# A change to a kernel

A Trainium2 kernel in raw Bass. Each change is traced through the code before it is run; then its result is given, and at the end why.

## The inputs

The reference program's inputs, by name, type and shape:

~~~text
x: float32 [3125, 128]
src: int32 [103125]
dst: int32 [103125]
edge_type_1000: int32 [103125]
edge_type_32: int32 [103125]
edge_type_8: int32 [103125]
edge_weight: float32 [103125]
node_type_16: int32 [3125]
L0_gnn_dual_layer: float32 [1000, 256]
L0_gnn_conv_w: float32 [256, 1]
L0_gnn_conv_b: float32 [1]
L1_gnn_W1: float32 [128, 256]
L1_gnn_b1: float32 [256]
L1_gnn_W2: float32 [256, 128]
L1_gnn_b2: float32 [128]
L2_gnn_rel_emb: float32 [8, 128, 128]
L3_gnn_Wk: float32 [2, 16, 128, 128]
L3_gnn_Wq: float32 [2, 16, 128, 128]
L3_gnn_Wv: float32 [2, 16, 128, 128]
L3_gnn_Wa: float32 [2, 16, 128, 128]
L3_gnn_Watt: float32 [2, 8, 32, 16, 16]
L3_gnn_Wmsg: float32 [2, 8, 32, 16, 16]
L3_gnn_pri: float32 [2, 8, 32]
L3_gnn_skip: float32 [2, 16]
L3_gnn_ln_g: float32 [2, 128]
L3_gnn_ln_b: float32 [2, 128]
L3_gnn_ff_w: float32 [128, 128]
L3_gnn_ff_b: float32 [128]
~~~

## The kernel

This version passes the check below. Parts that the changes do not touch are left out, as marked.

~~~python
from contextlib import ExitStack
import numpy as np
import concourse.bass as bass
from concourse import mybir
F32, BF16, I32, U32 = mybir.dt.float32, mybir.dt.bfloat16, mybir.dt.int32, mybir.dt.uint32
ALU = mybir.AluOpType
ACT = mybir.ActivationFunctionType
AX_X = mybir.AxisListType.X
P = 128
N_NODES, D, N_EDGES = 3125, 128, 103125
NT = -(-N_NODES // P)
N_PAD = NT * P
N_REL, HID = 1000, 256
R8, R16, R32, HEADS, HS, LAYERS = 8, 16, 32, 8, 16, 2
RH = -(-N_REL // P)
EC = -(-N_EDGES // P)
EG = 13
EI = EC // (2 * EG)
assert EC == 2 * EG * EI
GC = 8
NCH = -(-((N_EDGES + NT * (P - 1)) // P + 1) // (2 * GC)) * 2 * GC
IT = NCH // (2 * GC)
NSLOT = NCH * P
RD, RS = 5, 3
BIG = float(2.0 ** 100)
# ... lines 26 to 29 left out
    def sb(self, name, shape, dt=F32):
        return self.ctx.enter_context(self.nc.sbuf_tensor(f"{self.name}_{name}", shape, dt))
    def ps(self, name, shape, dt=F32):
        return self.ctx.enter_context(self.nc.psum_tensor(f"{self.name}_{name}", shape, dt))
    def sem(self, name):
        s = self.nc.alloc_semaphore(f"{self.name}_{name}")
        self.sems.append(s)
        return s
# ... lines 38 to 47 left out
        self.eng, self.sem, self.n = eng, sem, 0
    def link(self, ins):
        self.n += 1
        ins.then_inc(self.sem, 1)
        self.eng.wait_ge(self.sem, self.n)
# ... lines 53 to 65 left out
def later(count):
    return not (isinstance(count, int) and count == 0)
def load_tiles(nc, eng_type, tile_of, g, n):
    _, tiles = nc.values_load_multi_w_load_instructions(
        tile_of[0:1, bass.ds(g * GC, n)], engines=[eng_type], min_val=0, max_val=NT - 1,
        skip_runtime_bounds_check_because="a count of tiles that start at the chunk or before, less one")
    return list(tiles)
def wide(ap, n):
    return ap.unsqueeze(2).broadcast_to([ap.shape[0], ap.shape[1], n])
def over(ap, n):
    return ap.unsqueeze(1).broadcast_to([ap.shape[0], n, ap.shape[1]])
# ... lines 77 to 81 left out
            def _(pool):
                nc.gpsimd.iota(S.iota_row[:], [[1, P]], base=0, channel_multiplier=0,
                               allow_small_or_imprecise_dtypes=True).then_inc(s_iota, 1)
                nc.gpsimd.iota(S.iota_part[:], [[1, 1]], base=0, channel_multiplier=1,
                               allow_small_or_imprecise_dtypes=True).then_inc(s_iota, 1)
            @block.sync
            def _(sp):
                sp.dma_start(S.x[:], x.rearrange("(a p) d -> p a d", p=P)).then_inc(s_load, 16)
                sp.wait_ge(s_load, 16)
# ... lines 91 to 103 left out
    W = EG * P
# ... lines 105 to 110 left out
        table = ph.sb("table", [P, RH])
# ... lines 112 to 122 left out
        s_row = [ph.sem(f"row{k}") for k in range(2)]
        s_low = [ph.sem(f"low{k}") for k in range(2)]
        s_hot = [ph.sem(f"hot{k}") for k in range(2)]
# ... lines 126 to 199 left out
            def _(act):
                act.wait_ge(s_dve, 20)
                nc.scalar.activation(S.dinv[:], S.dinv[:], ACT.Sqrt).then_inc(s_zero, 1)
# ... lines 203 to 222 left out
def phase_rank(nc, S, name, tile, slot, tile_of):
    NB = NT + 1
# ... lines 225 to 232 left out
        last = ph.sb("last", [P, NB])
        start = ph.sb("start", [P, NB])
        tiles_i = ph.sb("tiles_i", [NT, 1], I32)
        tiles = ph.sb("tiles", [NT, 1])
        first = ph.sb("first", [NT, 1])
        chunk_no = ph.sb("chunk_no", [NT, NCH])
        past = ph.sb("past", [NT, NCH])
        ps = ph.ps("ps", [P, 512])
        ps_t = ph.ps("ps_t", [P, 512])
# ... lines 242 to 245 left out
            def _(pool):
                nc.gpsimd.iota(chunk_no[:], [[1, NCH]], base=0, channel_multiplier=0,
                               allow_small_or_imprecise_dtypes=True).then_inc(s_io, 1)
# ... lines 249 to 309 left out
        s_fill, s_init, s_go = ph.sem("fill"), ph.sem("init"), ph.sem("go")
# ... lines 311 to 347 left out
def phase_max(nc, S, name, records, tile_of):
    with Phase(nc, name) as ph:
        hot = ph.sb("hot", [P, 2, GC, P], BF16)
        miss = ph.sb("miss", [P, 2, GC, P], BF16)
        part = ph.sb("part", [P, NCH, 3], BF16)
        rest = ph.sb("rest", [P, NCH, 1])
        parts_t = ph.sb("parts_t", [3, 2, GC * P], BF16)
        top = ph.sb("top", [P, 2, GC])
        ps_m = ph.ps("m", [P, 2, 1024])
        ps_p = ph.ps("p", [3, 2, GC * P])
        s_hot, s_miss, s_pt, s_cp, s_full, s_read = ([ph.sem(f"{n}{k}") for k in range(2)]
                                                     for n in ("hot", "miss", "pt", "cp", "full", "read"))
        s_split, s_up = ph.sem("split"), ph.sem("up")
        fields = records[:].bitcast(F32)
        with nc.Block() as block:
# ... lines 363 to 405 left out
            def _(pe):
# ... lines 407 to 417 left out
                def _(i, first, last):
                    for k in range(2):
# ... lines 420 to 422 left out
                        pe.wait_ge(s_cp[k], i + 1)
# ... lines 424 to 426 left out
                        for b in range(2):
                            bank = ps_m[:, k, b * 512:(b + 1) * 512]
                            nc.tensor.matmul(bank, S.sel1[:], parts_t[:, k, b * 512:(b + 1) * 512], start=True, stop=False,
                                             skip_group_check=True)
                            for c in range(4):
# ... lines 432 to 575 stand in the diff
        key = ph.sb("key", [P, NCH])
        key_wide = ph.sb("key_wide", [P, 2, GC, P])
# ... lines 578 to 586 left out
        s_wide, s_row, s_below, s_count, s_rank, s_move, s_moved, s_back = (
            [ph.sem(f"{n}{k}") for k in range(2)] for n in ("wide", "row", "below", "count", "rank", "move", "moved", "back"))
# ... lines 589 to 670 left out
def phase_segments(nc, S, rec):
    fields = rec[:].bitcast(F32)
    BLOCKS = [(b, min(P, NCH - b * P)) for b in range(-(-NCH // P))]
    NB, GB = len(BLOCKS), P // GC
    NG = NCH // GC
    with Phase(nc, "segments") as ph:
        row = ph.sb("row", [P, NB, P])
# ... lines 678 to 683 left out
        s_iota, s_dve, s_tr, s_cp, s_pick, s_out, s_end = (ph.sem(n) for n in ("iota", "dve", "tr", "cp", "pick", "out", "end"))
        with nc.Block() as block:
            @block.gpsimd
            def _(pool):
                nc.gpsimd.iota(gap[:], [[-GC, GB], [-1, GC], [0, HEADS]], base=0, channel_multiplier=1,
                               allow_small_or_imprecise_dtypes=True).then_inc(s_iota, 1)
# ... lines 690 to 708 left out
            def _(act):
                act.wait_ge(s_dve, 1)
                act.wait_ge(s_tr, 1)
                for b, n in BLOCKS:
                    cp = nc.scalar.copy(row[0:n, b, :], ps_a[0:n, b // 4, b % 4, :])
# ... lines 714 to 717 left out
                for m in range(NG // 4):
                    act.wait_ge(s_pick, m + 1)
                    nc.scalar.copy(S.reset[:, m * 4:m * 4 + 4, :].rearrange("p g e -> p (g e)"), ps_p[:, m % 2, :]).then_inc(s_out, 1)
            @block.vector
            def _(dve):
                ch = Chain(dve, s_dve)
                ch.link(nc.vector.memset(row[:], 0.0))
                dve.wait_ge(s_cp, 1)
                ch.link(nc.vector.tensor_tensor(ends[:, :, 0:P - 1], row[:, :, 0:P - 1], row[:, :, 1:P], ALU.not_equal))
                ch.link(nc.vector.tensor_scalar(starts[:, :, 1:P], ends[:, :, 0:P - 1], -BIG, None, ALU.mult))
                ch.link(nc.vector.memset(starts[:, :, 0:1], -BIG))
# ... lines 729 to 752 stand in the diff
                @each(pool, IT)
                def _(i):
                    for k in range(2):
                        if later(i):
                            pool.wait_ge(s_score[k], i)
                        nc.gpsimd.tensor_copy(index[:, k, :], records[:, bass.ds((i * 2 + k) * GC, GC), field]).then_inc(s_ix, 1)
                        pool.wait_ge(s_ix, i * 2 + k + 1)
                        pool.sem_inc(s_go, 1)
# ... lines 761 to 766 stand in the diff
                    if later(n):
# ... lines 768 to 773 stand in the diff
                                                 ps_s[:, 0:P], -BIG, ALU.add, ALU.max).then_inc(s_scan, 1)
                def find(g, k, n):
                    dve.wait_ge(s_tb, g + 1)
                    if later(n):
                        dve.wait_ge(s_sel[k], n)
# ... lines 779 to 814 stand in the diff
                        nc.vector.tensor_reduce(score[:, k].rearrange(flat), ring[:, k].rearrange("p c (h d) -> p (c h) d", d=HS),
# ... lines 816 to 861 stand in the diff
                    if later(g):
                        pe.wait_ge(s_found, g)
                    pe.sem_inc(s_step, 1)
# ... lines 865 to 876 stand in the diff
                    tiles = load_tiles(nc, mybir.EngineType.PE, tile_of, i * 2 + 1, GC if last else 2 * GC)
                    for k in range(2):
                        g = i * 2 + k
                        before = not (first and not k)
                        if before:
                            turn_back(g - 1, 1 - k)
                        pe.wait_ge(s_score[k], i + 1)
                        if later(g):
                            pe.wait_ge(s_scan, g)
                        pe.sem_inc(s_step, 1)
                        nc.tensor.transpose(ps_s[:, 0:P], score[:, k].rearrange(flat), S.ident[:]).then_inc(s_ts, 1)
                        if before:
                            select(g - 1, 1 - k, i - 1 + k)
                        if not (last and k):
# ... lines 891 to 896 stand in the diff
        ps = ph.ps("ps", [P, 2, 512])
        s_tr, s_cp = ph.sem("tr"), ph.sem("cp")
        with nc.Block() as block:
            @block.tensor
            def _(pe):
                for g, tiles in enumerate(GROUPS):
                    if g >= 2:
                        pe.wait_ge(s_cp, g - 1)
# ... lines 905 to 908 left out
            def _(act):
                for g, tiles in enumerate(GROUPS):
                    act.wait_ge(s_tr, g + 1)
                    n = len(tiles) * P
                    nc.scalar.copy(target[:, g * 512:g * 512 + n], ps[:, g % 2, 0:n]).then_inc(s_cp, 1)
def phase_expand(nc, S, name, source_t, matrix, table):
    C = matrix.shape[1]
    U, TI, RING = C // 512, 5, 5
    rows = table.rearrange("(a p t) d -> a p (t d)", p=P, a=NT)
# ... lines 918 to 920 left out
        ps = ph.ps("ps", [P, RING, 512])
        s_left = ph.sem("left")
        s_mm, s_ev, s_wr = ([ph.sem(f"{n}{r}") for r in range(RING)] for n in ("mm", "ev", "wr"))
# ... lines 924 to 941 left out
            def _(act):
                @each(act, NT // TI)
                def _(i):
                    for u in range(1, TI * U, 2):
                        evacuate(act, nc.scalar.copy, i, u)
# ... lines 947 to 973 left out
        only = ph.sb("only", [P, R16, P])
        ps = [ph.ps(f"ps{o}", [P, 512]) for o in range(n_out)]
        s_in, s_ev = ph.sem("in"), ph.sem("ev")
        s_only, s_mm = ([ph.sem(f"{n}{k}") for k in range(2)] for n in ("only", "mm"))
        with nc.Block() as block:
            @block.sync
            def _(sp):
                sp.dma_start(types[:], node_type.partition_broadcast(P)).then_inc(s_in, 16)
                for o, weight in enumerate(weights):
                    sp.dma_start(w[:, o], weight.rearrange("t d o -> d t o")).then_inc(s_in, 16)
# ... lines 984 to 1013 left out
                def _(a):
                    act.wait_ge(s_mm[1], a + 1)
                    for o, (target, _, function) in enumerate(outs):
                        nc.scalar.activation(target[:, bass.ds(a * P, P)], ps[o][:, 0:P], function).then_inc(s_ev, 1)
def phase_heads(nc, S, name, matrix, weight, pri=None):
# ... lines 1019 to 1043 left out
        s_dve, s_wr = ph.sem("dve"), ph.sem("wr")
        with nc.Block() as block:
            @block.vector
            def _(dve):
                nc.vector.tensor_tensor(target[:], source[:], wide(S.dinv[:], D), ALU.mult).then_inc(s_dve, 1)
            @block.sync
            def _(sp):
                sp.wait_ge(s_dve, 1)
                sp.dma_start(table.rearrange("(a p) d -> p a d", p=P), target[:]).then_inc(s_wr, 16)
                sp.wait_ge(s_wr, 16)
# ... lines 1054 to 1061 left out
        ps_o = ph.ps("o", [P, 512])
# ... lines 1063 to 1065 left out
            def _(sp):
                sp.dma_start(w1[:], W1).then_inc(s_in, 16)
                sp.dma_start(w2[:], W2.rearrange("(h p) o -> p h o", p=P)).then_inc(s_in, 16)
                for h in range(HB):
                    sp.dma_start(bias[:, h:h + 1], b1[h * P:(h + 1) * P].unsqueeze(1)).then_inc(s_in, 16)
# ... lines 1071 to 1097 left out
            def _(dve):
                @each(dve, NT)
                def _(a):
                    dve.wait_ge(s_o, a + 1)
                    nc.vector.tensor_copy(target[:, bass.ds(a, 1), :], ps_o[:, 0:D].unsqueeze(1)).then_inc(s_ev, 1)
# ... lines 1103 to 1115 left out
def phase_norm(nc, S, name, prepare, out, loads=(), finish=None, bias=None, alpha=None):
# ... lines 1117 to 1119 left out
        ph.s_root, ph.s_alpha = ph.sem("root"), ph.sem("alpha")
# ... lines 1121 to 1124 left out
                def _(sp):
                    for target, source in loads:
                        sp.dma_start(target, source).then_inc(s_in, 16)
# ... lines 1128 to 1143 left out
def phase_output(nc, S, source_t, weight, bias, out):
# ... lines 1145 to 1148 left out
        ps = ph.ps("ps", [P, 2, 512])
# ... lines 1150 to 1152 left out
            def _(sp):
                sp.dma_start(w[:], weight).then_inc(s_in, 16)
                sp.dma_start(b[:], bias.partition_broadcast(P)).then_inc(s_in, 16)
# ... lines 1156 to 1175 left out
    with Phase(nc, "store") as ph:
        s_wr = ph.sem("wr")
        with nc.Block() as block:
            @block.sync
            def _(sp):
                full = N_NODES // P
                sp.dma_start(out[0:full * P, :].rearrange("(a p) d -> p a d", p=P), S.x[:, 0:full, :]).then_inc(s_wr, 16)
                sp.dma_start(out[full * P:N_NODES, :], S.x[0:N_NODES - full * P, full, :]).then_inc(s_wr, 16)
                sp.wait_ge(s_wr, 32)
class Arrays:
    pass
def gnn_program(nc, A, out):
    S = Arrays()
    main = ExitStack()
    def sb(scope, name, shape, dt=F32):
        return scope.enter_context(nc.sbuf_tensor(name, shape, dt))
# ... lines 1192 to 1197 stand in the diff
    with main:
        S.iota_row, S.iota_part = sb(main, "iota_row", [P, P]), sb(main, "iota_part", [P, 1])
        S.ident, S.before, S.ones = sb(main, "ident", [P, P]), sb(main, "before", [P, P]), sb(main, "ones", [P, P])
        S.ident4_bf, S.eps = sb(main, "ident4_bf", [P, 4, P], BF16), sb(main, "eps", [P, 1])
        S.sel1 = sb(main, "sel1", [3, P], BF16)
        S.x, S.h = sb(main, "x", [P, NT, D]), sb(main, "h", [P, NT, D])
        S.acc = sb(main, "acc", [P, NT, D + HEADS])
        S.dinv, S.var = sb(main, "dinv", [P, NT]), sb(main, "var", [P, NT])
        S.mx = sb(main, "mx", [P, NT, HEADS])
        rec_d, tile_d = sb(main, "rec_d", [P, NCH, RD], I32), sb(main, "tile_d", [1, NCH], I32)
        phase_constants(nc, S, A["x"], A["node_type"])
        with ExitStack() as first:
            rec_s, tile_s = sb(first, "rec_s", [P, NCH, RS], I32), sb(first, "tile_s", [1, NCH], I32)
            with ExitStack() as edges:
# ... lines 1212 to 1221 left out
                phase_scatter(nc, S, "scat_d", S.slot,
                              (lambda c: S.raw[:, 2, c], lambda c: S.dst_b[:, c].bitcast(I32), lambda c: S.weight[:, c].bitcast(I32),
                               lambda c: S.row8[:, c], lambda c: S.row32[:, c]),
# ... lines 1225 to 1231 stand in the diff
            ch.link(nc.vector.reciprocal(total[:], total[:]))
            ch.link(nc.vector.tensor_tensor(y[:], S.acc[:, :, 0:D], wide(total[:], D), ALU.mult))
            ch.link(nc.vector.scalar_tensor_tensor(out=y[:], in0=y[:], scalar=0.0, in1=S.x[:], op0=ALU.max, op1=ALU.add))
            ch.link(nc.vector.reciprocal(S.dinv[:], S.dinv[:]))
        phase_norm(nc, S, "norm0", after_attention, S.x)
# ... lines 1237 to 1242 stand in the diff
            bias = sb(gcn, "b2", [P, D])
            phase_scaled_table(nc, S, "table1", S.x, t, rows)
# ... lines 1245 to 1249 left out
                    def _(dve):
                        ch = Chain(dve, s_dve)
                        ch.link(nc.vector.tensor_tensor(t[:], t[:], S.acc[:, :, 0:D], ALU.add))
                        ch.link(nc.vector.tensor_tensor(t[:], t[:], wide(S.dinv[:], D), ALU.mult))
# ... lines 1254 to 1270 left out
                    def _(sp):
                        sp.dma_start(matrix[:].rearrange("p (t o) -> p t o", t=R8), A["rel_emb"].rearrange("t d o -> d t o")).then_inc(s_in, 16)
                        sp.wait_ge(s_in, 16)
# ... lines 1274 to 1279 left out
        for layer in range(LAYERS):
            old = S.x if layer == 0 else S.h
            with ExitStack() as hgt:
                q = sb(hgt, f"q{layer}", [P, NT, D])
                with ExitStack() as pre:
# ... lines 1285 to 1291 left out
                    phase_heads(nc, S, f"att{layer}", matrix, A["Watt"][layer], A["pri"][layer])
                    phase_expand(nc, S, f"expk{layer}", kt, matrix, k_rows)
# ... lines 1294 to 1301 stand in the diff
                with Phase(nc, f"hag_{layer}") as ph:
                    s_dve = ph.sem("dve")
# ... lines 1304 to 1371 left out
    A = {n[3:]: nc.dram_tensor(n, a.shape, mybir.dt.from_np(a.dtype), kind="ExternalInput").ap() for n, a in arrays.items()}
# ... lines 1373 to 1376 left out
~~~

## The check

Each version is built for the chip and then run in the instruction-level simulator with its race detector on. The run must end, and the outputs must be finite and agree with the reference within bounds. A version can fail by a data race, a semaphore race, a deadlock, NaN or inf, wrong values, a read of memory that it has not written, or a refusal by the build. The simulator fills memory that was never written with NaN and refuses most reads of bytes that still belong to an earlier tile.

## Change 1, to the kernel above

~~~diff
--- before.py
+++ after.py
@@ -432,144 +432,6 @@
                                 mm = nc.tensor.matmul(bank[:, c * P:(c + 1) * P], miss[:, k, b * 4 + c, :], S.ident4_bf[:, 0, :],
                                                       start=False, stop=(c == 3), skip_group_check=True)
                         mm.then_inc(s_full[k], 1)
-def phase_sum(nc, S, name, H, records, tile_of, table, field, weight=False):
-    W = D + H
-    with Phase(nc, name) as ph:
-        ring = ph.sb("ring", [P, 2, GC, D])
-        index = ph.sb("index", [P, 2, GC], U32)
-        hot = ph.sb("hot", [P, 2, GC, P])
-        ps_o = ph.ps("o", [P, 2, 2, 2, 256])
-        s_gath, s_hot, s_val = ([ph.sem(f"{n}{k}") for k in range(2)] for n in ("gath", "hot", "val"))
-        s_full = [[ph.sem(f"full{k}{h}") for h in range(2)] for k in range(2)]
-        s_add = [ph.sem(f"add{h}") for h in range(2)]
-        s_ix, s_init, s_go = ph.sem("ix"), ph.sem("init"), ph.sem("go")
-        if H:
-            hot_t = ph.sb("hot_t", [P, 2, GC, P])
-            dist = ph.sb("dist", [P, 2, GC, H])
-            wt = ph.sb("wt", [P, 2, GC, H])
-            ps_t = ph.ps("t", [P, 512])
-            ps_e = ph.ps("e", [P, 512])
-            s_tr, s_tc, s_me, s_dist, s_exp = (ph.sem(n) for n in ("tr", "tc", "me", "dist", "exp"))
-        fields = records[:].bitcast(F32)
-        with nc.Block() as block:
-            @block.gpsimd
-            def _(pool):
-                @each(pool, IT)
-                def _(i):
-                    for k in range(2):
-                        if later(i):
-                            pool.wait_ge(s_full[k][1], i)
-                        nc.gpsimd.tensor_copy(index[:, k, :], records[:, bass.ds((i * 2 + k) * GC, GC), field]).then_inc(s_ix, 1)
-                        pool.wait_ge(s_ix, i * 2 + k + 1)
-                        pool.sem_inc(s_go, 1)
-                        for c in range(GC):
-                            pool.indirect_dma_start(ring[:, k, c, :], None, table,
-                                                    bass.IndirectOffsetOnAxis(ap=index[:, k, c:c + 1], axis=0)).then_inc(s_gath[k], 16)
-            @block.vector
-            def _(dve):
-                def one_hot(g, k, n):
-                    if later(n):
-                        dve.wait_ge(s_full[k][1], n)
-                    nc.vector.tensor_tensor(hot[:, k], over(S.iota_row[:], GC), wide(fields[:, bass.ds(g * GC, GC), 1], P),
-                                            ALU.is_equal).then_inc(s_hot[k], 1)
-                def distance(g, k):
-                    dve.wait_ge(s_me, g + 1)
-                    nc.vector.tensor_tensor(dist[:, k], S.score_of[:, bass.ds(g * GC, GC), 0:H],
-                                            ps_e[:, 0:GC * H].rearrange("p (c h) -> p c h", h=H),
-                                            ALU.subtract).then_inc(s_dist, 1)
-                def add_up(g, k, n, tiles):
-                    for h in range(2):
-                        dve.wait_ge(s_full[k][h], n + 1)
-                        for c in range(4):
-                            a = S.acc[:, bass.ds(tiles[h * 4 + c], 1), 0:W]
-                            nc.vector.tensor_tensor(a, a, ps_o[:, h, c // 2, c % 2:c % 2 + 1, 0:W], ALU.add).then_inc(s_add[h], 1)
-                            dve.wait_ge(s_add[h], g * 4 + c + 1)
-                nc.vector.memset(S.acc[:], 0.0).then_inc(s_init, 1)
-                dve.wait_ge(s_init, 1)
-                one_hot(0, 0, 0)
-                if H:
-                    distance(0, 0)
-                @both_ends(dve, IT)
-                def _(i, first, last):
-                    if first:
-                        tiles = [None] * GC + load_tiles(nc, mybir.EngineType.DVE, tile_of, 0, GC)
-                    else:
-                        tiles = load_tiles(nc, mybir.EngineType.DVE, tile_of, i * 2 - 1, 2 * GC)
-                    for k in range(2):
-                        g = i * 2 + k
-                        if not (last and k):
-                            one_hot(g + 1, 1 - k, i + k)
-                        if not (first and not k):
-                            add_up(g - 1, 1 - k, i - 1 + k, tiles[k * GC:(k + 1) * GC])
-                        if H and not (last and k):
-                            distance(g + 1, 1 - k)
-                        if H:
-                            dve.wait_ge(s_exp, g + 1)
-                            dve.wait_ge(s_gath[k], (i + 1) * (GC * 16))
-                            rows = ring[:, k].rearrange("p c (h d) -> p (c h) d", h=H)
-                            nc.vector.tensor_tensor(rows, rows, wide(wt[:, k].rearrange("p c h -> p (c h)"), D // H),
-                                                    ALU.mult).then_inc(s_val[k], 1)
-                        elif weight:
-                            dve.wait_ge(s_gath[k], (i + 1) * (GC * 16))
-                            nc.vector.tensor_tensor(ring[:, k], ring[:, k], wide(fields[:, bass.ds(g * GC, GC), 2], D),
-                                                    ALU.mult).then_inc(s_val[k], 1)
-                add_up(2 * IT - 1, 1, IT - 1, load_tiles(nc, mybir.EngineType.DVE, tile_of, 2 * IT - 1, GC))
-            if H:
-                @block.scalar
-                def _(act):
-                    @each(act, IT)
-                    def _(i):
-                        for k in range(2):
-                            g = i * 2 + k
-                            if later(i):
-                                act.wait_ge(s_full[k][1], i)
-                            for h in range(2):
-                                act.wait_ge(s_tr, g * 2 + h + 1)
-                                nc.scalar.copy(hot_t[:, k, h * 4:h * 4 + 4, :].rearrange("p c e -> p (c e)"), ps_t[:]).then_inc(s_tc, 1)
-                            act.wait_ge(s_dist, g + 1)
-                            nc.scalar.activation(wt[:, k], dist[:, k], ACT.Exp).then_inc(s_exp, 1)
-            @block.tensor
-            def _(pe):
-                def largest(g, k, n, tiles):
-                    pe.wait_ge(s_hot[k], n + 1)
-                    for h in range(2):
-                        if later(g * 2 + h):
-                            pe.wait_ge(s_tc, g * 2 + h)
-                        for c in range(4):
-                            mm = nc.tensor.transpose(ps_t[:, c * P:(c + 1) * P], hot[:, k, h * 4 + c, :], S.ident[:])
-                        mm.then_inc(s_tr, 1)
-                    pe.wait_ge(s_tc, g * 2 + 2)
-                    if later(g):
-                        pe.wait_ge(s_dist, g)
-                    for c in range(GC):
-                        mm = nc.tensor.matmul(ps_e[:, c * H:(c + 1) * H], hot_t[:, k, c, :],
-                                              S.mx[:, bass.ds(tiles[c], 1), 0:H].rearrange("p a h -> p (a h)"),
-                                              start=True, stop=True)
-                    mm.then_inc(s_me, 1)
-                if H:
-                    largest(0, 0, 0, load_tiles(nc, mybir.EngineType.PE, tile_of, 0, GC))
-                @both_ends(pe, IT)
-                def _(i, first, last):
-                    if H:
-                        tiles = load_tiles(nc, mybir.EngineType.PE, tile_of, i * 2 + 1, GC if last else 2 * GC)
-                    for k in range(2):
-                        g = i * 2 + k
-                        if H and not (last and k):
-                            largest(g + 1, 1 - k, i + k, tiles[k * GC:(k + 1) * GC])
-                        pe.wait_ge(s_hot[k], i + 1)
-                        if H or weight:
-                            pe.wait_ge(s_val[k], i + 1)
-                        else:
-                            pe.wait_ge(s_gath[k], (i + 1) * (GC * 16))
-                        for h in range(2):
-                            if later(g):
-                                pe.wait_ge(s_add[h], g * 4)
-                            for c in range(4):
-                                o = ps_o[:, h, c // 2, c % 2, :]
-                                mm = nc.tensor.matmul(o[:, 0:D], hot[:, k, h * 4 + c, :], ring[:, k, h * 4 + c, :], start=True, stop=True)
-                                if H:
-                                    mm = nc.tensor.matmul(o[:, D:W], hot[:, k, h * 4 + c, :], wt[:, k, h * 4 + c, :], start=True, stop=True)
-                            mm.then_inc(s_full[k][h], 1)
 def phase_order(nc, S, rec):
     fields = rec[:].bitcast(F32)
     with Phase(nc, "order") as ph:
@@ -729,24 +591,60 @@
                 ch.link(nc.vector.memset(ends[:, :, P - 1:P], 1.0))
                 dve.wait_ge(s_iota, 1)
                 ch.link(nc.vector.tensor_scalar(pick[:], gap[:].rearrange("p j c h -> p j (c h)"), 0.0, None, ALU.is_equal))
-def phase_scores(nc, S, name, records, tile_of, table, field, q):
+def phase_rows(nc, S, name, records, target):
+    BLOCKS = [(b, min(P, NCH - b * P)) for b in range(-(-NCH // P))]
+    fields = records[:].bitcast(F32)
+    with Phase(nc, name) as ph:
+        row = ph.sb("row", [P, len(BLOCKS), P], BF16)
+        ps = ph.ps("ps", [P, 2, 4, P])
+        s_tr, s_cp, s_wr = (ph.sem(n) for n in ("tr", "cp", "wr"))
+        with nc.Block() as block:
+            @block.tensor
+            def _(pe):
+                for b, n in BLOCKS:
+                    mm = nc.tensor.transpose(ps[0:n, b // 4, b % 4, :], fields[:, b * P:b * P + n, 1:2].rearrange("p c o -> p (c o)"),
+                                             S.ident[:])
+                mm.then_inc(s_tr, 1)
+            @block.scalar
+            def _(act):
+                act.wait_ge(s_tr, 1)
+                for b, n in BLOCKS:
+                    nc.scalar.copy(row[0:n, b, :], ps[0:n, b // 4, b % 4, :]).then_inc(s_cp, 1)
+            @block.sync
+            def _(sp):
+                for b, n in BLOCKS:
+                    sp.wait_ge(s_cp, b + 1)
+                    sp.dma_start(target[b * P * P:(b * P + n) * P].rearrange("(n e) -> n e", e=P), row[0:n, b, :]).then_inc(s_wr, 16)
+                sp.wait_ge(s_wr, len(BLOCKS) * 16)
+def split(nc, ch, source, parts, rest):
+    ch.link(nc.vector.tensor_copy(parts[:, :, 0, :], source))
+    ch.link(nc.vector.tensor_tensor(rest, source, parts[:, :, 0, :], ALU.subtract))
+    ch.link(nc.vector.tensor_copy(parts[:, :, 1, :], rest))
+    ch.link(nc.vector.tensor_tensor(rest, rest, parts[:, :, 1, :], ALU.subtract))
+    ch.link(nc.vector.tensor_copy(parts[:, :, 2, :], rest))
+def phase_scores(nc, S, name, records, tile_of, row_of, table, field, q):
+    HH = HEADS + 1
     with Phase(nc, name) as ph:
         ring = ph.sb("ring", [P, 2, GC, D])
         index = ph.sb("index", [P, 2, GC], U32)
+        row = ph.sb("row", [P, 2, GC * P], BF16)
         hot = ph.sb("hot", [P, 2, GC, P])
-        hot_t = ph.sb("hot_t", [P, 2, GC, P])
+        hot_t = ph.sb("hot_t", [P, 2, GC * P], BF16)
+        q_parts = ph.sb("q_parts", [P, NT, 3, D], BF16)
         score = ph.sb("score", [P, 2, GC, HEADS])
         running = ph.sb("running", [GC * HEADS, 2, P])
-        found = ph.sb("found", [P, 2, GC, HEADS + 1])
+        found = ph.sb("found", [P, 2, GC, HH])
         absent = ph.sb("absent", [P, GC, 1])
-        top = ph.sb("top", [P, GC, HEADS])
-        ps_t, ps_q = ph.ps("t", [P, 512]), ph.ps("q", [P, 1024])
+        top = ph.sb("top", [P, 2, GC, HEADS])
+        ps_q = ph.ps("q", [P, 2, 1024])
         ps_s, ps_b, ps_x = ph.ps("s", [GC * HEADS, 512]), ph.ps("b", [P, 512]), ph.ps("x", [P, 512])
-        s_gath, s_hot, s_score, s_kept, s_sel = ([ph.sem(f"{n}{k}") for k in range(2)] for n in ("gath", "hot", "score", "kept", "sel"))
-        s_ix, s_go, s_tr, s_tc, s_q, s_prod, s_ts, s_scan, s_tb, s_found, s_top, s_up, s_init, s_step = (
-            ph.sem(n) for n in ("ix", "go", "tr", "tc", "q", "prod", "ts", "scan", "tb", "found", "top", "up", "init", "step"))
+        s_gath, s_row, s_hot, s_turned, s_score, s_kept, s_sel = (
+            [ph.sem(f"{n}{k}") for k in range(2)] for n in ("gath", "row", "hot", "turned", "score", "kept", "sel"))
+        s_ix, s_go, s_q, s_prod, s_ts, s_scan, s_tb, s_found, s_top, s_up, s_init, s_step = (
+            ph.sem(n) for n in ("ix", "go", "q", "prod", "ts", "scan", "tb", "found", "top", "up", "init", "step"))
         fields = records[:].bitcast(F32)
         flat = "p c h -> p (c h)"
+        rest = S.acc[:].rearrange("p a d -> p (a d)")[:, 0:N_PAD].rearrange("p (a d) -> p a d", d=D)
         with nc.Block() as block:
             @block.gpsimd
             def _(pool):
@@ -761,6 +659,14 @@
                         for c in range(GC):
                             pool.indirect_dma_start(ring[:, k, c, :], None, table,
                                                     bass.IndirectOffsetOnAxis(ap=index[:, k, c:c + 1], axis=0)).then_inc(s_gath[k], 16)
+            @block.sync
+            def _(sp):
+                @each(sp, IT)
+                def _(i):
+                    for k in range(2):
+                        if later(i):
+                            sp.wait_ge(s_turned[k], i)
+                        sp.dma_start(row[:, k, :], row_of[bass.ds((i * 2 + k) * (GC * P), GC * P)].partition_broadcast(P)).then_inc(s_row[k], 16)
             @block.vector
             def _(dve):
                 def one_hot(g, k, n):
@@ -768,6 +674,11 @@
                         dve.wait_ge(s_sel[k], n)
                     nc.vector.tensor_tensor(hot[:, k], over(S.iota_row[:], GC), wide(fields[:, bass.ds(g * GC, GC), 1], P),
                                             ALU.is_equal).then_inc(s_hot[k], 1)
+                def one_hot_turned(g, k, n):
+                    dve.wait_ge(s_row[k], (n + 1) * 16)
+                    if later(n):
+                        dve.wait_ge(s_q, g - 1)
+                    nc.vector.tensor_scalar(hot_t[:, k, :], row[:, k, :], S.iota_part[:, 0:1], None, ALU.is_equal).then_inc(s_turned[k], 1)
                 def run_max(g, k):
                     dve.wait_ge(s_ts, g + 1)
                     nc.vector.tensor_tensor_scan(running[:, k, :], S.reset[:, bass.ds(g, 1), :].rearrange("p g e -> p (g e)"),
@@ -779,36 +690,38 @@
                     here = S.last[:, bass.ds(g * GC, GC)]
                     nc.vector.tensor_tensor(found[:, k, :, 0:HEADS], ps_b[:, 0:GC * HEADS].rearrange("p (c h) -> p c h", h=HEADS),
                                             wide(here, HEADS), ALU.mult)
-                    nc.vector.tensor_copy(found[:, k, :, HEADS:HEADS + 1], here.unsqueeze(2)).then_inc(s_found, 1)
-                def update(g, k, n, tiles):
+                    nc.vector.tensor_copy(found[:, k, :, HEADS:HH], here.unsqueeze(2)).then_inc(s_found, 1)
+                def collect(g, k, n):
                     dve.wait_ge(s_sel[k], n + 1)
-                    got = ps_x[:, 0:GC * (HEADS + 1)].rearrange("p (c h) -> p c h", h=HEADS + 1)
-                    nc.vector.tensor_scalar(absent[:], got[:, :, HEADS:HEADS + 1], BIG, -BIG, ALU.mult, ALU.add).then_inc(s_top, 1)
+                    got = ps_x[:, 0:GC * HH].rearrange("p (c h) -> p c h", h=HH)
+                    nc.vector.tensor_scalar(absent[:], got[:, :, HEADS:HH], BIG, -BIG, ALU.mult, ALU.add).then_inc(s_top, 1)
                     dve.wait_ge(s_top, g * 2 + 1)
-                    nc.vector.tensor_tensor(top[:], got[:, :, 0:HEADS], absent[:].broadcast_to([P, GC, HEADS]), ALU.add).then_inc(s_top, 1)
+                    nc.vector.tensor_tensor(top[:, k], got[:, :, 0:HEADS], absent[:].broadcast_to([P, GC, HEADS]), ALU.add).then_inc(s_top, 1)
+                def update(g, k, tiles):
                     dve.wait_ge(s_top, g * 2 + 2)
                     for c in range(GC):
                         mx = S.mx[:, bass.ds(tiles[c], 1), :]
-                        nc.vector.tensor_tensor(mx, mx, top[:, c:c + 1, :], ALU.max).then_inc(s_up, 1)
+                        nc.vector.tensor_tensor(mx, mx, top[:, k, c:c + 1, :], ALU.max).then_inc(s_up, 1)
                         dve.wait_ge(s_up, g * GC + c + 1)
-                nc.vector.memset(S.mx[:], -BIG).then_inc(s_init, 1)
-                dve.wait_ge(s_init, 1)
+                ch = Chain(dve, s_init)
+                nc.vector.memset(S.mx[:], -BIG)
+                split(nc, ch, q[:], q_parts, rest)
                 one_hot(0, 0, 0)
+                one_hot_turned(0, 0, 0)
+                one_hot_turned(1, 1, 0)
                 @both_ends(dve, IT)
                 def _(i, first, last):
-                    if first:
-                        tiles = [None] * GC + load_tiles(nc, mybir.EngineType.DVE, tile_of, 0, GC)
-                    else:
-                        tiles = load_tiles(nc, mybir.EngineType.DVE, tile_of, i * 2 - 1, 2 * GC)
+                    if not first:
+                        tiles = load_tiles(nc, mybir.EngineType.DVE, tile_of, i * 2 - 2, 2 * GC)
                     for k in range(2):
                         g = i * 2 + k
                         before = not (first and not k)
+                        dve.wait_ge(s_gath[k], (i + 1) * (GC * 16))
+                        dve.wait_ge(s_q, g + 1)
+                        nc.vector.tensor_tensor(ring[:, k], ring[:, k], ps_q[:, k, :].rearrange("p (c d) -> p c d", d=D),
+                                                ALU.mult).then_inc(s_prod, 1)
                         if before:
                             run_max(g - 1, 1 - k)
-                        dve.wait_ge(s_gath[k], (i + 1) * (GC * 16))
-                        dve.wait_ge(s_q, g + 1)
-                        nc.vector.tensor_tensor(ring[:, k], ring[:, k], ps_q[:].rearrange("p (c d) -> p c d", d=D),
-                                                ALU.mult).then_inc(s_prod, 1)
                         if later(i):
                             dve.wait_ge(s_kept[k], i)
                         dve.wait_ge(s_prod, g + 1)
@@ -816,46 +729,38 @@
                                                 AX_X, ALU.add).then_inc(s_score[k], 1)
                         if before:
                             find(g - 1, 1 - k, i - 1 + k)
+                        if not first:
+                            update(g - 2, k, tiles[k * GC:(k + 1) * GC])
+                        if before:
+                            collect(g - 1, 1 - k, i - 1 + k)
+                        if not last:
+                            one_hot_turned(g + 2, k, i + 1)
                         if not (last and k):
                             one_hot(g + 1, 1 - k, i + k)
-                        if before:
-                            update(g - 1, 1 - k, i - 1 + k, tiles[k * GC:(k + 1) * GC])
+                tiles = load_tiles(nc, mybir.EngineType.DVE, tile_of, 2 * IT - 2, 2 * GC)
                 run_max(2 * IT - 1, 1)
                 find(2 * IT - 1, 1, IT - 1)
-                update(2 * IT - 1, 1, IT - 1, load_tiles(nc, mybir.EngineType.DVE, tile_of, 2 * IT - 1, GC))
+                update(2 * IT - 2, 0, tiles[0:GC])
+                collect(2 * IT - 1, 1, IT - 1)
+                update(2 * IT - 1, 1, tiles[GC:2 * GC])
             @block.scalar
             def _(act):
-                def copies(g, k):
-                    if not isinstance(g, int) or g > 1:
-                        act.wait_ge(s_q, g - 1)
-                    for h in range(2):
-                        act.wait_ge(s_tr, g * 2 + h + 1)
-                        nc.scalar.copy(hot_t[:, k, h * 4:h * 4 + 4, :].rearrange("p c e -> p (c e)"), ps_t[:]).then_inc(s_tc, 1)
-                copies(0, 0)
-                @both_ends(act, IT)
-                def _(i, first, last):
-                    for k in range(2):
-                        g = i * 2 + k
-                        if not (last and k):
-                            copies(g + 1, 1 - k)
+                @each(act, IT)
+                def _(i):
+                    for k in range(2):
                         act.wait_ge(s_score[k], i + 1)
-                        nc.scalar.copy(S.score_of[:, bass.ds(g * GC, GC), :], score[:, k]).then_inc(s_kept[k], 1)
+                        nc.scalar.copy(S.score_of[:, bass.ds((i * 2 + k) * GC, GC), :], score[:, k]).then_inc(s_kept[k], 1)
             @block.tensor
             def _(pe):
                 def q_rows(g, k, n, tiles):
-                    pe.wait_ge(s_hot[k], n + 1)
-                    for h in range(2):
-                        if later(g * 2 + h):
-                            pe.wait_ge(s_tc, g * 2 + h)
-                        for c in range(4):
-                            mm = nc.tensor.transpose(ps_t[:, c * P:(c + 1) * P], hot[:, k, h * 4 + c, :], S.ident[:])
-                        mm.then_inc(s_tr, 1)
-                    pe.wait_ge(s_tc, g * 2 + 2)
-                    if later(g):
-                        pe.wait_ge(s_prod, g)
+                    pe.wait_ge(s_turned[k], n + 1)
+                    if later(n):
+                        pe.wait_ge(s_prod, g - 1)
                     for c in range(GC):
-                        mm = nc.tensor.matmul(ps_q[:, c * P:(c + 1) * P], hot_t[:, k, c, :],
-                                              q[:, bass.ds(tiles[c], 1), :].rearrange("p a d -> p (a d)"), start=True, stop=True)
+                        for t in range(3):
+                            mm = nc.tensor.matmul(ps_q[:, k, c * P:(c + 1) * P], hot_t[:, k, c * P:(c + 1) * P],
+                                                  q_parts[:, bass.ds(tiles[c], 1), t, :].rearrange("p a d -> p (a d)"),
+                                                  start=(t == 0), stop=(t == 2))
                     mm.then_inc(s_q, 1)
                 def turn_back(g, k):
                     pe.wait_ge(s_scan, g + 1)
@@ -865,12 +770,14 @@
                     nc.tensor.transpose(ps_b[:, 0:GC * HEADS], running[:, k, :], S.ident[0:GC * HEADS, 0:GC * HEADS]).then_inc(s_tb, 1)
                 def select(g, k, n):
                     pe.wait_ge(s_found, g + 1)
+                    pe.wait_ge(s_hot[k], n + 1)
                     if later(g):
                         pe.wait_ge(s_top, g * 2)
                     for c in range(GC):
-                        mm = nc.tensor.matmul(ps_x[:, c * (HEADS + 1):(c + 1) * (HEADS + 1)], hot[:, k, c, :], found[:, k, c, :],
+                        mm = nc.tensor.matmul(ps_x[:, c * HH:(c + 1) * HH], hot[:, k, c, :], found[:, k, c, :],
                                               start=True, stop=True)
                     mm.then_inc(s_sel[k], 1)
+                pe.wait_ge(s_init, 5)
                 q_rows(0, 0, 0, load_tiles(nc, mybir.EngineType.PE, tile_of, 0, GC))
                 @both_ends(pe, IT)
                 def _(i, first, last):
@@ -891,6 +798,152 @@
                             q_rows(g + 1, 1 - k, i + k, tiles[k * GC:(k + 1) * GC])
                 turn_back(2 * IT - 1, 1)
                 select(2 * IT - 1, 1, IT - 1)
+def phase_sum(nc, S, name, H, records, tile_of, table, field, row_of=None, weight=False):
+    W = D + H
+    with Phase(nc, name) as ph:
+        ring = ph.sb("ring", [P, 2, GC, W])
+        index = ph.sb("index", [P, 2, GC], U32)
+        hot = ph.sb("hot", [P, 2, GC, P])
+        ps_o = ph.ps("o", [P, 2, 3, 512])
+        s_gath, s_hot, s_val, s_full, s_add = ([ph.sem(f"{n}{k}") for k in range(2)] for n in ("gath", "hot", "val", "full", "add"))
+        s_ix, s_init, s_go = ph.sem("ix"), ph.sem("init"), ph.sem("go")
+        if H:
+            row = ph.sb("row", [P, 2, GC * P], BF16)
+            hot_t = ph.sb("hot_t", [P, 2, GC * P], BF16)
+            mx_parts = ph.sb("mx_parts", [P, NT, 3, H], BF16)
+            rest = ph.sb("rest", [P, NT, H])
+            dist = ph.sb("dist", [P, 2, GC, H])
+            ps_e = ph.ps("e", [P, 2, 512])
+            s_row, s_turned = ([ph.sem(f"{n}{k}") for k in range(2)] for n in ("row", "turned"))
+            s_me, s_dist, s_exp, s_split = (ph.sem(n) for n in ("me", "dist", "exp", "split"))
+        fields = records[:].bitcast(F32)
+        def sums(k, c):
+            return ps_o[:, k, c // 3, (c % 3) * W:(c % 3 + 1) * W]
+        with nc.Block() as block:
+            @block.gpsimd
+            def _(pool):
+                @each(pool, IT)
+                def _(i):
+                    for k in range(2):
+                        if later(i):
+                            pool.wait_ge(s_full[k], i)
+                        nc.gpsimd.tensor_copy(index[:, k, :], records[:, bass.ds((i * 2 + k) * GC, GC), field]).then_inc(s_ix, 1)
+                        pool.wait_ge(s_ix, i * 2 + k + 1)
+                        pool.sem_inc(s_go, 1)
+                        for c in range(GC):
+                            pool.indirect_dma_start(ring[:, k, c, 0:D], None, table,
+                                                    bass.IndirectOffsetOnAxis(ap=index[:, k, c:c + 1], axis=0)).then_inc(s_gath[k], 16)
+            if H:
+                @block.sync
+                def _(sp):
+                    @each(sp, IT)
+                    def _(i):
+                        for k in range(2):
+                            if later(i):
+                                sp.wait_ge(s_turned[k], i)
+                            sp.dma_start(row[:, k, :], row_of[bass.ds((i * 2 + k) * (GC * P), GC * P)].partition_broadcast(P)).then_inc(s_row[k], 16)
+            @block.vector
+            def _(dve):
+                def one_hot(g, k, n):
+                    if later(n):
+                        dve.wait_ge(s_full[k], n)
+                    nc.vector.tensor_tensor(hot[:, k], over(S.iota_row[:], GC), wide(fields[:, bass.ds(g * GC, GC), 1], P),
+                                            ALU.is_equal).then_inc(s_hot[k], 1)
+                def one_hot_turned(g, k, n):
+                    dve.wait_ge(s_row[k], (n + 1) * 16)
+                    if later(n):
+                        dve.wait_ge(s_me, g - 1)
+                    nc.vector.tensor_scalar(hot_t[:, k, :], row[:, k, :], S.iota_part[:, 0:1], None, ALU.is_equal).then_inc(s_turned[k], 1)
+                def distance(g, k):
+                    dve.wait_ge(s_me, g + 1)
+                    nc.vector.tensor_tensor(dist[:, k], S.score_of[:, bass.ds(g * GC, GC), 0:H],
+                                            ps_e[:, k, 0:GC * H].rearrange("p (c h) -> p c h", h=H),
+                                            ALU.subtract).then_inc(s_dist, 1)
+                def add_up(k, n, tiles):
+                    dve.wait_ge(s_full[k], n + 1)
+                    for c in range(GC):
+                        a = S.acc[:, bass.ds(tiles[c], 1), 0:W]
+                        nc.vector.tensor_tensor(a, a, sums(k, c).unsqueeze(1), ALU.add).then_inc(s_add[k], 1)
+                        dve.wait_ge(s_add[k], n * GC + c + 1)
+                nc.vector.memset(S.acc[:], 0.0).then_inc(s_init, 1)
+                dve.wait_ge(s_init, 1)
+                one_hot(0, 0, 0)
+                if H:
+                    split(nc, Chain(dve, s_split), S.mx[:, :, 0:H], mx_parts, rest[:])
+                    one_hot_turned(0, 0, 0)
+                    one_hot_turned(1, 1, 0)
+                    distance(0, 0)
+                @both_ends(dve, IT)
+                def _(i, first, last):
+                    if first:
+                        tiles = [None] * GC + load_tiles(nc, mybir.EngineType.DVE, tile_of, 0, GC)
+                    else:
+                        tiles = load_tiles(nc, mybir.EngineType.DVE, tile_of, i * 2 - 1, 2 * GC)
+                    for k in range(2):
+                        g = i * 2 + k
+                        if H:
+                            dve.wait_ge(s_exp, g + 1)
+                            dve.wait_ge(s_gath[k], (i + 1) * (GC * 16))
+                            nc.vector.tensor_tensor(ring[:, k, :, 0:D].rearrange("p c (h d) -> p c h d", h=H),
+                                                    ring[:, k, :, 0:D].rearrange("p c (h d) -> p c h d", h=H),
+                                                    ring[:, k, :, D:W].unsqueeze(3).broadcast_to([P, GC, H, D // H]),
+                                                    ALU.mult).then_inc(s_val[k], 1)
+                            if not (last and k):
+                                distance(g + 1, 1 - k)
+                        elif weight:
+                            dve.wait_ge(s_gath[k], (i + 1) * (GC * 16))
+                            nc.vector.tensor_tensor(ring[:, k], ring[:, k], wide(fields[:, bass.ds(g * GC, GC), 2], D),
+                                                    ALU.mult).then_inc(s_val[k], 1)
+                        if not (last and k):
+                            one_hot(g + 1, 1 - k, i + k)
+                        if H and not last:
+                            one_hot_turned(g + 2, k, i + 1)
+                        if not (first and not k):
+                            add_up(1 - k, i - 1 + k, tiles[k * GC:(k + 1) * GC])
+                add_up(1, IT - 1, load_tiles(nc, mybir.EngineType.DVE, tile_of, 2 * IT - 1, GC))
+            if H:
+                @block.scalar
+                def _(act):
+                    @each(act, IT)
+                    def _(i):
+                        for k in range(2):
+                            if later(i):
+                                act.wait_ge(s_full[k], i)
+                            act.wait_ge(s_dist, i * 2 + k + 1)
+                            nc.scalar.activation(ring[:, k, :, D:W], dist[:, k], ACT.Exp).then_inc(s_exp, 1)
+            @block.tensor
+            def _(pe):
+                def largest(g, k, n, tiles):
+                    pe.wait_ge(s_turned[k], n + 1)
+                    if later(n):
+                        pe.wait_ge(s_dist, g - 1)
+                    for c in range(GC):
+                        for t in range(3):
+                            mm = nc.tensor.matmul(ps_e[:, k, c * H:(c + 1) * H], hot_t[:, k, c * P:(c + 1) * P],
+                                                  mx_parts[:, bass.ds(tiles[c], 1), t, :].rearrange("p a h -> p (a h)"),
+                                                  start=(t == 0), stop=(t == 2))
+                    mm.then_inc(s_me, 1)
+                if H:
+                    pe.wait_ge(s_split, 5)
+                    largest(0, 0, 0, load_tiles(nc, mybir.EngineType.PE, tile_of, 0, GC))
+                @both_ends(pe, IT)
+                def _(i, first, last):
+                    if H:
+                        tiles = load_tiles(nc, mybir.EngineType.PE, tile_of, i * 2 + 1, GC if last else 2 * GC)
+                    for k in range(2):
+                        g = i * 2 + k
+                        if H and not (last and k):
+                            largest(g + 1, 1 - k, i + k, tiles[k * GC:(k + 1) * GC])
+                        pe.wait_ge(s_hot[k], i + 1)
+                        if H or weight:
+                            pe.wait_ge(s_val[k], i + 1)
+                        else:
+                            pe.wait_ge(s_gath[k], (i + 1) * (GC * 16))
+                        if later(i):
+                            pe.wait_ge(s_add[k], i * GC)
+                        for c in range(GC):
+                            mm = nc.tensor.matmul(sums(k, c), hot[:, k, c, :], ring[:, k, c, :], start=True, stop=True)
+                        mm.then_inc(s_full[k], 1)
 def phase_transpose(nc, S, name, source, target):
     GROUPS = [range(a, min(a + 4, NT)) for a in range(0, NT, 4)]
     with Phase(nc, name) as ph:
@@ -1192,6 +1245,7 @@
     def dram(name, shape, dt=F32):
         return nc.dram_tensor(name, shape, dt, kind="Internal").ap()
     rec_d_dram, rec_s_dram = dram("rec_d_dram", (NSLOT, RD), I32), dram("rec_s_dram", (NSLOT, RS), I32)
+    row_d, row_s = dram("row_d", (NSLOT,), BF16), dram("row_s", (NSLOT,), BF16)
     rows = dram("rows", (N_PAD, D))
     rows8 = dram("rows8", (N_PAD * R8, D))
     k_rows, v_rows = dram("k_rows", (N_PAD * R32, D)), dram("v_rows", (N_PAD * R32, D))
@@ -1225,7 +1279,8 @@
                               RD, rec_d_dram, rec_d)
             S.score_of = sb(first, "score_of0", [P, NCH, 1])
             phase_max(nc, S, "max0", rec_s, tile_s)
-            phase_sum(nc, S, "sum0", 1, rec_s, tile_s, A["x"], 0)
+            phase_rows(nc, S, "rows_s", rec_s, row_s)
+            phase_sum(nc, S, "sum0", 1, rec_s, tile_s, A["x"], 0, row_s)
         def after_attention(dve, ch, y, ph):
             total = ph.sb("total", [P, NT])
             ch.link(nc.vector.tensor_scalar(total[:], S.acc[:, :, D:D + 1].rearrange("p a o -> p (a o)"), 1e-30, None, ALU.max))
@@ -1237,6 +1292,7 @@
         S.last, S.reset = sb(main, "last", [P, NCH]), sb(main, "reset", [GC * HEADS, NCH // GC, P], BF16)
         phase_order(nc, S, rec_d)
         phase_segments(nc, S, rec_d)
+        phase_rows(nc, S, "rows_d", rec_d, row_d)
         with ExitStack() as gcn:
             t = sb(gcn, "t", [P, NT, D])
             xt = sb(gcn, "xt1", [P, N_PAD])
@@ -1294,8 +1350,8 @@
                     phase_heads(nc, S, f"msg{layer}", matrix, A["Wmsg"][layer])
                     phase_expand(nc, S, f"expv{layer}", vt, matrix, v_rows)
                 S.score_of = sb(hgt, f"score_of{layer + 1}", [P, NCH, HEADS])
-                phase_scores(nc, S, f"max{layer + 1}", rec_d, tile_d, k_rows, 4, q)
-                phase_sum(nc, S, f"sum{layer + 4}", HEADS, rec_d, tile_d, v_rows, 4)
+                phase_scores(nc, S, f"max{layer + 1}", rec_d, tile_d, row_d, k_rows, 4, q)
+                phase_sum(nc, S, f"sum{layer + 4}", HEADS, rec_d, tile_d, v_rows, 4, row_d)
             with ExitStack() as post:
                 hag = sb(post, f"hag{layer}", [P, NT, D])
                 xt = sb(post, f"xt4{layer}", [P, N_PAD])
~~~

### Trace

1. Hunks in order.
- The old `phase_sum` is removed from its place.
- New `phase_rows` (2 PSUM banks, `row`, `s_tr/s_cp/s_wr`) and `split`.
- `phase_scores`: `row`, bf16 `hot_t`, `q_parts`, two-slot `top` and `ps_q`, `s_row`, `s_turned`; `ps_t`, `s_tr`, `s_tc` go. A sync block is new. `update` splits into `collect` and a late `update`.
- `phase_sum` returns: `ring` of width W, `ps_o [P,2,3,512]`, `ps_e [P,2,512]`, `mx_parts`, `s_full[k]`, `s_add[k]`.
- `row_d`, `row_s` in DRAM; two `phase_rows` calls; new arguments.

2. Constants: NT = 25, N_PAD = 3200, NCH = 832, IT = 52, 104 groups.

3. `phase_rows`: 7 blocks, the last with n = 64. PE transposes all seven into `ps[0:n, b//4, b%4, :]`, and only the last carries `s_tr`. The Trainium skill states that matmuls complete in program order, so `act.wait_ge(s_tr, 1)` covers all. Only the written `0:n` rows are copied and stored. The DRAM index is (b·128+n)·128+e, that is chunk·128+slot, and the reader takes `(i*2+k)*1024` onward: the same layout. Values that can match are 0..127, exact in bf16. `s_wr` is waited at its total of 112. `rows_d` follows `phase_order` and `phase_segments`; `rows_s` precedes `sum0`. Written before read.

4. PSUM totals. Scores: `ps_q` 4 banks plus `ps_s`, `ps_b`, `ps_x` = 7. Sum: 6 + 2 = 8, exactly 16 KiB. `phase_max` also holds 4 + 4. In `sums`, 3·136 = 408 ≤ 512 columns and c//3 reaches 2, so no output crosses a bank. SBUF growth in scores is about 15.6 KiB (`q_parts` 19200, `row` 4096, less a halved `hot_t`); the visible residents plus this phase come to about 180 KB per partition, well under 208 KiB.

5. Does a three-part group lose its partial sum? `start=(t == 0), stop=(t == 2)` runs the three matmuls of one c back to back. The next c's start clears the bank's bits, not data, and earlier columns are already complete. Both operands are bf16; three parts carry about 24 bits. `hot_t[p, c*P+e]` is row == p, the wanted K by M layout.

6. `memset(S.mx[:], -BIG)` lost its semaphore. Is it ordered with `update`? The first `split` instruction follows on VectorE, a strict FIFO by the skill page, and its `s_init` increment is waited by `Chain`; `found` is published through its second instruction alike. `split` has five links, matching `pe.wait_ge(s_init, 5)`. `rest` lies in `S.acc`: 3200 of 3400 floats, scratch that the next `phase_sum` sets to zero.

7. Scores, row and turned hot. First trips: turned(0,0,0) and turned(1,1,0) wait `s_row[k]` 16. Sync reloads slot k at i = 1 after `s_turned[k]` 1, so the read of `row` is finished. turned(2,0,1) waits `s_row[0]` 32 and `s_q` 1, which is q_rows(0): `hot_t[:,0]` is free. Middle g = 50: turned(52) waits `s_q` 51, that is q_rows(50). Each k gets 1 + 51 = 52 turned steps against 52 loads.

8. `ps_q`: q_rows(g) waits `s_prod` g−1, so product g−2 has read slot k. q_rows(g+1) writes the other slot's pair of banks, and PE trip g's `s_score` wait ahead of it already covers product(g). No collision.

9. Is there a cycle between DVE and PE? At DVE trip g the product needs q_rows(g), issued at the end of PE trip g−1. That needs score(g−1), found(g−2), and `s_top` 2(g−2), collect(g−3): all earlier in DVE order. run_max(g−1) needs the transpose of PE trip g−1. find(g−1) needs turn_back(g−1), which needs only run_max(g−1) and found(g−2). collect(g−1) needs select(g−1), whose `s_hot` came in trip g−2 (or before the loop) and whose `s_score` came just before. PE's next q_rows(g+1) uses a turned row made in trip g−1. Trip 0: `before` is false and PE goes on to q_rows(1) with turned(1) ready. No cycle.

10. `top` and `absent`. Trip g runs update(g−2), which waits `s_top` 2(g−2)+2, before collect(g−1): so `absent`'s last reader is finished. collect(g−1) writes slot 1−k, last read by update(g−3), closed by its `s_up` waits. Tiles: at i = 1, load from group 0; slices 0:8 and 8:16 are groups 0 and 1, used at g = 2 and 3. The tail updates 102 and 103, with `s_up` reaching 832. Every group is updated once, in order.

11. One-slot `ps_x`: select(g) waits `s_top` 2g, collect(g−1) complete. `hot`: one_hot(g+1) waits `s_sel` of g−1. `score` slot k: `s_kept[k]` i, and run_max(g−2) has already waited that transpose.

12. Sum, `ring` of width W. Pool gathers into 0:D, ACT writes D:W; both wait `s_full[k]` i, the end of the matmuls that read that slot. DVE waits `s_exp` and `s_gath`, then increments `s_val`; PE waits it and so inherits both. The multiply has operands of three free dims, [8, H, 128/H], with equal shapes; the skill names a three 3-D pattern layout for this instruction. `dist`: distance(g+1) follows the `s_exp` g+1 wait, so the slot's exp(g−1) is done.

13. Sum order: distance(g+1) in trip g needs largest(g+1), first in PE trip g, behind PE trip g−1. That trip needs val(g−1), hot(g−1) and add_up(g−3), all before DVE trip g. largest(g+1) needs turned(g+1) from trip g−1 or the prologue and dist(g−1). add_up(g−1) needs the matmuls of g−1, which have their inputs. At the last trip turned(g+2) is skipped; the final add_up(1, 51) waits `s_full[1]` 52. `s_add[k]` i·8 equals eight adds per earlier use.

14. `ps_o` slots use three banks each, PE on one and DVE on the other; `ps_e` likewise. `S.mx` of −2^100 splits exactly with zero remainders, so no NaN. Empty slots give zero columns in both turned forms.

15. The H = 0 calls are left out; a positional `weight` would land in `row_of`. The printed lines do not show them.

16. Forecast: a pass. The riskiest access is the two-slot `hot_t` overwritten two groups ahead of use, closed by `dve.wait_ge(s_q, g - 1)` and, in the sum, `dve.wait_ge(s_me, g - 1)`.

Verdict before the run: it passes the check (chance of passing: 83 in 100).

### Result

The version passed the check.

## Why change 1 passed

A near version failed with a data race:

~~~text
PsumBankConflict: PSUM bank conflict (core 0): PE WRITE(sum0_e) and the earlier DVE READ(sum0_e) both use PSUM bank 6, partitions 0-31, and nothing orders them: the earlier instruction is DVE instruction #2444 and engine PE is only synchronized with DVE instructions through #2443.
Prior Instruction I-2484 : DVE TensorTensor wait:S[sum0_me]>=1 out=[dt.float32@sum0_dist_set:[[16, 128], [1, 8]]] in=[dt.float32@score_of0_set:[[832, 128], [1, 8]], dt.float32@sum0_e_set:[[512, 128], [1, 8]]] op=AluOpType.subtract  update:S[sum0_dist]++1
[cut]
~~~

From that version to this one:

~~~diff
--- before.py
+++ after.py
@@ -814,5 +814,5 @@
             rest = ph.sb("rest", [P, NT, H])
             dist = ph.sb("dist", [P, 2, GC, H])
-            ps_e = ph.ps("e", [P, 2, 256])
+            ps_e = ph.ps("e", [P, 2, 512])
             s_row, s_turned = ([ph.sem(f"{n}{k}") for k in range(2)] for n in ("row", "turned"))
             s_me, s_dist, s_exp, s_split = (ph.sem(n) for n in ("me", "dist", "exp", "split"))
~~~

The place that could most easily have broken is `ps_e`. TensorE fills one slot for group 1 while VectorE's `distance` may still read the other for group 0. The `s_dist` wait does not forbid this overlap: `if later(n): pe.wait_ge(s_dist, g - 1)` in `largest` covers the slot's last reader, `distance(g-2)`, not `distance(g-1)`, and for group 1 it is left out.

`ps_e = ph.ps("e", [P, 2, 512])` keeps it right. A slot is 512 × 4 = 2048 bytes, one bank. `ps_o` has six banks and `ps_e` two, eight in all.

In the near version `[P, 2, 256]` is 2 × 256 × 4 = 2048 bytes, so both slots share one bank. The message shows it: the DVE read waits `S[sum0_me]>=1`, which fits `distance(0, 0)`, and the unordered PE write is to `sum0_e`, both in bank 6. The writer is likely `largest(1, 1, 0, ...)`: its `s_turned[1]` wait reaches `one_hot_turned(1, 1, 0)`, printed just before `distance(0, 0)`, which fits #2443 and #2444.

The deciding rule is the Trainium skill's PSUM page: two engines may not be in one bank and quadrant at once, even at different addresses. The message applies the same rule.

The trace in hindsight. Step 14 decided it, with step 4's bank count, but it gave the point one phrase, "`ps_e` likewise", and step 16 named `hot_t` as the riskiest access instead.

Step 4 is false in "about 15.6 KiB": 19200 + 4096 − 4096 is 19200 bytes, and `top` adds 256, so 19456 bytes, 19.0 KiB. Its phase total of about 180 KB stands: the printed buffers come to 179376 bytes.

Step 15 rested on left-out lines, the calls without heads. The pass settles that doubt and the space total for the build and the simulator; a chip run is not run.

To carry over. When a PSUM buffer is split into slots so that TensorE can write one while VectorE reads the other in the same quadrant, work out each slot's size in bytes: unless each slot keeps to 2 KiB banks of its own, waits that order only the same slot's reuse are not enough.
